# A change to a kernel

A Trainium2 kernel in raw Bass. Each change is traced through the code before it is run; then its result is given, and at the end why.

## The inputs

From the reference program:

~~~python
kernel_name = 'mk_gnn_preln_d4_gnn_r32_cd8cd6'
~~~

The reference program's inputs, by name, type and shape:

~~~text
x: float32 [3125, 128]
src: int32 [100000]
dst: int32 [100000]
edge_attr_16: float32 [100000, 16]
edge_attr_3: float32 [100000, 3]
L0_gnn_W_msg1: float32 [259, 128]
L0_gnn_b_msg1: float32 [128]
L0_gnn_W_msg2: float32 [128, 128]
L0_gnn_b_msg2: float32 [128]
L0_gnn_W_gate: float32 [256, 128]
L0_gnn_b_gate: float32 [128]
L0_gnn_W_upd1: float32 [256, 128]
L0_gnn_b_upd1: float32 [128]
L0_gnn_W_upd2: float32 [128, 128]
L0_gnn_b_upd2: float32 [128]
L0_gnn_ln_gamma: float32 [128]
L0_gnn_ln_beta: float32 [128]
L1_gnn_Ws: float32 [5, 128, 128]
L1_gnn_bs: float32 [5, 128]
L1_gnn_ews: float32 [5, 128, 16]
L1_gnn_ebs: float32 [5, 128]
L2_gnn_W1: float32 [128, 256]
L2_gnn_a1_src: float32 [256]
L2_gnn_a1_dst: float32 [256]
L2_gnn_b1: float32 [256]
L2_gnn_W2: float32 [256, 128]
L2_gnn_a2_src: float32 [128]
L2_gnn_a2_dst: float32 [128]
L2_gnn_b2: float32 [128]
L3_gnn_W: float32 [128, 128]
L3_gnn_att: float32 [4, 64]
~~~

## The kernel

This version passes the check below. Parts that the changes do not touch are left out, as marked.

~~~python
import concourse.bass as bass
from concourse import mybir
from contextlib import ExitStack
N, D, E = 3125, 128, 100000
P = 125
NT = N // P
EP = 128
ET = 4
CE = EP * ET
NC = 196
TILES = NC * ET
WD = 25
# ... lines 13 to 32 left out
AX = mybir.AxisListType
RMAX = bass.bass_isa.ReduceOp.max
class Serial:
    def __init__(self, eng, sem, base=0):
        self.eng, self.sem, self.base, self.n = eng, sem, base, 0
    def __call__(self, ins):
        self.n += 1
        ins.then_inc(self.sem, 1)
        self.eng.wait_ge(self.sem, self.base + self.n)
# ... lines 42 to 45 left out
def prepare(nc, t, a, keep):
    with ExitStack() as ctx:
        sb = lambda n, s, d: ctx.enter_context(nc.sbuf_tensor("A_" + n, s, d))
        pb = lambda n, s, d: ctx.enter_context(nc.psum_tensor("A_" + n, s, d))
        sem = lambda n: ctx.enter_context(nc.semaphore("A_" + n))
        two = lambda n, s, d: [sb(f"{n}{u}", s, d) for u in range(2)]
        CT = keep["CT_all"]
# ... lines 53 to 59 left out
        hT = two("hT", [D, 4 * P], F32)
# ... lines 61 to 75 left out
        psC = pb("psC", [EP, 512], F32)
        (wloads, wc_in, feat_in, src_in, dst_in, last_in, iotas, chain, var_ready, std_ready, shift_ready, h_ready, hT_ps, hT_ready, pq_ps,
         p_ready, q_based, q_hi, q_rest, q_mid, q_ready, left_ready, cnt_ready, row_ready, row_stored, leave_ready, leave_stored, one_ready,
         stored, tabled, zeroed, feat_hi, feat_rest, feat_mid, feat_lo, feat_stored, wp_ready, pad_stored) = (sem(n) for n in (
# ... lines 80 to 83 left out
        x_in = [sem(f"x_in{u}") for u in range(B)]
        pq_stored = [sem(f"pq_stored{u}") for u in range(2)]
        h_stored = [sem(f"h_stored{u}") for u in range(B)]
# ... lines 87 to 91 left out
        def _(sp):
# ... lines 93 to 101 left out
            for g in range(G):
# ... lines 103 to 106 left out
                sp.dma_start(tiles(t["P"], g), p_out[g % 2][:, 0:n, :]).then_inc(pq_stored[g % 2], 16)
# ... lines 108 to 110 left out
                for m in range(3):
                    sp.dma_start(tiles(t["Q"][m, 0:N, :], g), q_part[m][g % 2][:, 0:n, :]).then_inc(pq_stored[g % 2], 16)
            for m in range(3):
                sp.dma_start(t["Q"][m, N:N + 3 * WD, :], q_part[m][(G - 1) % 2][0:3 * WD, 0, :]).then_inc(pad_stored, 16)
# ... lines 115 to 122 left out
        def _(pool):
            i = nc.gpsimd.iota
            kw = dict(allow_small_or_imprecise_dtypes=True)
            i(edges_of[:, :], pattern=[[WD, NW - 1]], base=WD, channel_multiplier=0, **kw).then_inc(iotas, 1)
            i(step_id[:, :], pattern=[[1, STEPS]], base=0, channel_multiplier=0, **kw).then_inc(iotas, 1)
            i(chunk_id[:, :], pattern=[[HP, 2]], base=0, channel_multiplier=1, **kw).then_inc(iotas, 1)
            i(keep["rowid"][:, :], pattern=[[0, 1]], base=0, channel_multiplier=1, **kw).then_inc(iotas, 1)
            i(keep["iota_key"][:, :], pattern=[[1, HOT]], base=0, channel_multiplier=0, **kw).then_inc(iotas, 1)
            i(keep["iota_d"][:, :], pattern=[[1, WD]], base=0, channel_multiplier=0, **kw).then_inc(iotas, 1)
            for s in range(8, ROOM // 2):
                nc.gpsimd.memset(CT[:, 2 * s * N:2 * (s + 1) * N].bitcast(F32), 0.0).then_inc(iotas, 1)
            pool.wait_ge(iotas, 6 + ROOM // 2 - 8)
        @block.scalar
        def _(act):
# ... lines 137 to 158 left out
            def root(g):
                i0, n = groups[g]
                act.wait_ge(var_ready, g + 1)
                nc.scalar.activation(dev[:, 3, i0:i0 + n], dev[:, 2, i0:i0 + n], ACT.Sqrt).then_inc(std_ready, 1)
# ... lines 163 to 194 left out
            for g in range(G):
# ... lines 196 to 198 left out
                if g < 4:
                    for s in (2 * g, 2 * g + 1):
                        nc.scalar.copy(CT[:, 2 * s * N:2 * (s + 1) * N].bitcast(F32), zero_from).then_inc(zeroed, 1)
# ... lines 202 to 214 left out
            nc.scalar.copy(room[:, 0:N], zero_from).then_inc(zeroed, 1)
            nc.scalar.copy(room[:, N:(3 * N + 1) // 2], zero_from[:, 0:(N + 1) // 2]).then_inc(zeroed, 1)
# ... lines 217 to 246 left out
        def _(dve):
# ... lines 248 to 261 left out
            def spread(g):
# ... lines 263 to 266 left out
                v.scalar_tensor_tensor(out=dev[:, 1, c], in0=mv[:, c, 0], scalar=-1.0, in1=dev[:, 0, c], op0=ALU.mult, op1=ALU.mult).then_inc(shift_ready, 1)
            def turned(g):
# ... lines 269 to 272 left out
                v.tensor_copy(hT[g % 2][:, 0:w_], psT[g % 2][:, 0:w_]).then_inc(hT_ready, 1)
# ... lines 274 to 297 left out
            def leaves():
# ... lines 299 to 310 left out
                v.tensor_scalar(keep["lo"][:], dst[:], float(-HALF_N), None, ALU.add).then_inc(row_ready, 1)
# ... lines 312 to 328 left out
                link(v.tensor_scalar(keep["base"][0:3 * WD, :], keep["far"][0:3 * WD, :], float(WD), float(-HALF_N), ALU.mult, ALU.add))
# ... lines 330 to 335 left out
            def edge_tables():
# ... lines 337 to 343 left out
                v.scalar_tensor_tensor(out=key, in0=four(win[:]), scalar=float(WD), in1=place, op0=ALU.mult, op1=ALU.add).then_inc(tabled, 1)
# ... lines 345 to 366 left out
def edge_loop(nc, t, a, keep):
    with ExitStack() as ctx:
        sb = lambda n, s, d: ctx.enter_context(nc.sbuf_tensor("B_" + n, s, d))
        pb = lambda n, s, d: ctx.enter_context(nc.psum_tensor("B_" + n, s, d))
        sem = lambda n: ctx.enter_context(nc.semaphore("B_" + n))
        two = lambda n, s, d: [sb(f"{n}{u}", s, d) for u in range(2)]
        V = 4
        U = 2 * V
        KQ = 3 * WD
        K = KQ + 27
        CT = keep["CT_all"][:, 0:NT * N].rearrange("p (s d) -> p s d", d=N)
# ... lines 378 to 381 left out
        hT = [sb(f"hT{u}", [K, CE], BF16) for u in range(V)]
# ... lines 383 to 387 left out
        psC = [[pb(f"psC{u}{b}", [EP, 512], F32) for b in range(2)] for u in range(2)]
        psG = [pb(f"psG{u}", [WD, 512], F32) for u in range(2)]
        four_in = [sem(f"four_in{u}") for u in range(2)]
        feat_in = [sem(f"feat_in{u}") for u in range(V)]
        sums_stored = [sem(f"sums_stored{u}") for u in range(2)]
        landed = keep["landed"]
        (fixed, primed, rel_ready, hT_ready, hot_ready, q_ps, c_ps, g_ps, pre_ready, relu_done, c_out, g_out, p_ready, attr_used, go) = (sem(n) for n in (
# ... lines 395 to 415 left out
        def _(sp):
# ... lines 417 to 419 left out
            def body(k, u, i):
                f, b = u % V, u // V
                c = chunk(sp, k)
                if f == 0:
                    sp.wait_ge(q_ps, k + V)
                    sp.wait_ge(attr_used, k + V)
                    sp.dma_start(place[b][:], row_v[:, bass.ds(c * CE, V * CE)].broadcast_to([KQ, V * CE])).then_inc(four_in[b], 16)
# ... lines 427 to 430 left out
                    sp.dma_start(attr[b][:], a["attr16"][:, bass.ds(c, V), :, :]).then_inc(four_in[b], 16)
                sp.wait_ge(q_ps, k + 5)
                sp.dma_start(hT[f][KQ:K, :], feat_v[:, bass.ds(c * CE, CE)]).then_inc(feat_in[f], 16)
# ... lines 434 to 452 left out
        def _(dve):
# ... lines 454 to 463 left out
            def prepare_step(k, u, i):
                b, f, j = u % 2, u % V, u // V
                c = chunks[u] = chunk(dve, k)
                v.tensor_scalar(rel[b][:], keep["ab"][:, bass.ds(c, 1), :].squeeze(1), keep["far"][:, bass.ds(k, 1)], None, ALU.subtract).then_inc(rel_ready, 1)
# ... lines 468 to 472 left out
                v.tensor_scalar(hT[f][0:KQ, :], place[j][:, bass.ds(at * CE, CE)], keep["base"][0:KQ, bass.ds(k, 1)], keep["rowmod"][0:KQ, :], ALU.subtract, ALU.is_equal).then_inc(hT_ready, 1)
# ... lines 474 to 479 left out
                dve.wait_ge(g_ps, k + 1)
                v.tensor_tensor(hot_d[f][:], keep["iota_d"][:].unsqueeze(1).broadcast_to([EP, ET, WD]),
                                rel[b][:, ET:2 * ET].unsqueeze(2).broadcast_to([EP, ET, WD]), ALU.is_equal).then_inc(hot_ready, 1)
                v.tensor_copy(msg[f][:, :, 1:AW], attr[j][:, bass.ds(at, 1), :, :].squeeze(1)).then_inc(attr_used, 1)
            def add(k, u, i):
# ... lines 485 to 488 left out
                v.tensor_tensor(msg[f][:, :, 17:MW], psE[b][:], pg[:, bass.ds(c % RING, 1), :, :].squeeze(1), ALU.add).then_inc(pre_ready, 1)
# ... lines 490 to 499 left out
        def _(act):
# ... lines 501 to 506 left out
            def take_sums(k, u, i, c, c0):
                b, f, j = u % 2, u % V, u // V
                at = 0 if f == 0 else ahead(f + c0, c)
                act.wait_ge(g_ps, k + 5)
                nc.scalar.activation(prev[b][:], psG[b][:, 0:MW], ACT.Copy, scale=keep["same"][0:WD, bass.ds(k + 1, 1)])
                nc.scalar.copy(sums[j][:, bass.ds(at, 1), :].squeeze(1), psG[b][:, 0:MW]).then_inc(g_out, 1)
# ... lines 513 to 517 left out
            def body(k, u, i):
# ... lines 519 to 521 left out
                for s in range(2):
                    act.wait_ge(c_ps, k * 2 + s + 5)
                    s0, n = s * HALF[0], HALF[s]
                    nc.scalar.copy(CT[:, s0:s0 + n, bass.ds(w * WD, WD)], psC[b][s][:, 0:n * WD].rearrange("p (s d) -> p s d", d=WD)).then_inc(c_out, 1)
# ... lines 526 to 536 left out
        def _(pe):
            pe.sem_inc(q_ps, 2 * V)
            pe.sem_inc(c_ps, 4)
            pe.sem_inc(g_ps, 4)
# ... lines 541 to 554 left out
            def counts(k, u):
# ... lines 556 to 558 left out
                for s in range(2):
# ... lines 560 to 564 left out
                    nc.tensor.matmul(psC[b][s][:, 0:n * WD], keep["ident16"][:], CT[:, s0:s0 + n, bass.ds(w * WD, WD)], start=False, stop=True).then_inc(c_ps, 1)
            def sum_up(k, u):
# ... lines 567 to 571 left out
                nc.tensor.matmul(psG[b][:, 0:MW], keep["ident32"][0:WD, 0:WD], prev[1 - b][:], start=False, stop=True).then_inc(g_ps, 1)
# ... lines 573 to 583 left out
def node_update(nc, t, a, keep):
    with ExitStack() as ctx:
        sb = lambda n, s, d: ctx.enter_context(nc.sbuf_tensor("C_" + n, s, d))
        pb = lambda n, s, d: ctx.enter_context(nc.psum_tensor("C_" + n, s, d))
        sem = lambda n: ctx.enter_context(nc.semaphore("C_" + n))
        two = lambda n, s, d: [sb(f"{n}{u}", s, d) for u in range(2)]
        B = 3
        GC = 4 * P
        groups = [(g, min(4, NT - g)) for g in range(0, NT, 4)]
        G = len(groups)
        CT = keep["CT"]
# ... lines 595 to 602 left out
        hT, gate, new = two("hT", [D, GC], F32), two("gate", [D, GC], F32), two("new", [D, GC], F32)
# ... lines 604 to 606 left out
        psH, psS, psU, psG, psV = (pb(n, [D, 512], F32) for n in ("psH", "psS", "psU", "psG", "psV"))
        psX = pb("psX", [AW, 512], F32)
        psO = [pb(f"psO{u}", [P, 4, D], F32) for u in range(2)]
        (loads, wT_ps, wT_out, w_ps, w_out, turned, hT_out, u_ps, g_ps, up_out, gate_out, v_ps, new_ready, back_ps, shift1, normed1,
         x_based, x_ready, shift2, h_ready, chain, diag, sT_out, eT_out, x_in, x_stored, var1, std1, var2, std2) = (sem(n) for n in (
            "loads", "wT_ps", "wT_out", "w_ps", "w_out", "turned", "hT_out", "u_ps", "g_ps", "up_out", "gate_out", "v_ps", "new_ready",
            "back_ps", "shift1", "normed1", "x_based", "x_ready", "shift2", "h_ready", "chain", "diag", "sT_out", "eT_out", "x_in", "x_stored", "var1", "std1", "var2", "std2"))
        s_in = [sem(f"s_in{u}") for u in range(2)]
        ext_stored = [sem(f"ext_stored{u}") for u in range(2)]
        h_in, h_stored = [sem(f"h_in{u}") for u in range(2)], [sem(f"h_stored{u}") for u in range(B)]
# ... lines 617 to 621 left out
        def _(sp):
            def load(g):
# ... lines 624 to 626 left out
                sp.dma_start(s[g % 2][:, 0:groups[g][1], :], tiles(t["S"][0:N, :], g)).then_inc(s_in[g % 2], 16)
# ... lines 628 to 665 left out
        def _(pe):
# ... lines 667 to 670 left out
            nc.tensor.matmul(psG[0:1, 0:2 * D], bm2[:], wa[:].rearrange("p k n -> p (k n)"), start=True, stop=True).then_inc(w_ps, 1)
# ... lines 672 to 721 left out
        def _(act):
# ... lines 723 to 727 left out
            def take(g):
# ... lines 729 to 732 left out
                if g >= 2:
                    act.wait_ge(g_ps, g - 1)
                    act.wait_ge(new_ready, g - 1)
                nc.scalar.copy(hT[g % 2][:, 0:w], psH[:, 0:w]).then_inc(hT_out, 1)
# ... lines 737 to 739 left out
            def root(g, k, ready, done):
                if 0 <= g < G:
                    i0, n = groups[g]
                    act.wait_ge(ready, g + 1)
                    nc.scalar.activation(dev[:, k, 1, i0:i0 + n], dev[:, k, 0, i0:i0 + n], ACT.Sqrt).then_inc(done, 1)
# ... lines 745 to 763 left out
            for g in range(G + 2):
                take(g + 1)
                if g < G:
# ... lines 767 to 771 left out
                    act.wait_ge(g_ps, g + 1)
                    if g >= 2:
                        act.wait_ge(new_ready, g - 1)
                    nc.scalar.activation(gate[g % 2][:, 0:w], psG[:, 0:w], ACT.Sigmoid, bias=bg[:]).then_inc(gate_out, 1)
# ... lines 776 to 780 left out
        def _(dve):
            link = Serial(dve, chain)
# ... lines 783 to 787 left out
            v.tensor_copy(wd[:], psG[0:1, 0:2 * D].rearrange("p (k n) -> p k n", n=D)).then_inc(w_out, 1)
# ... lines 789 to 797 left out
            def spread(g, k, done, ready):
                if 0 <= g < G:
# ... lines 800 to 802 left out
                    link(v.reciprocal(dev[:, k, 3, c], dev[:, k, 1, c]))
                    v.scalar_tensor_tensor(out=dev[:, k, 2, c], in0=mv[:, k, 0:n, 0], scalar=-1.0, in1=dev[:, k, 3, c], op0=ALU.mult, op1=ALU.mult).then_inc(ready, 1)
# ... lines 805 to 808 left out
            def second(g):
# ... lines 810 to 814 left out
                link(v.tensor_tensor(og, og, gamma[:].unsqueeze(1).broadcast_to([P, n, D]), ALU.mult))
# ... lines 816 to 819 left out
            def take(g):
                if g < G:
                    w = groups[g][1] * P
                    dve.wait_ge(turned, g + 1)
                    if g:
                        dve.wait_ge(g_ps, g)
                    v.tensor_copy(sT[:, 0:w], psS[:, 0:w]).then_inc(sT_out, 1)
            take(0)
            for g in range(G + 2):
                take(g + 1)
                if g < G:
# ... lines 831 to 835 left out
                    link(v.scalar_tensor_tensor(out=new[g % 2][:, c], in0=psV[:, c], scalar=bu2[:], in1=hT[g % 2][:, c], op0=ALU.add, op1=ALU.subtract))
                    dve.wait_ge(gate_out, g + 1)
                    link(v.tensor_tensor(new[g % 2][:, c], new[g % 2][:, c], gate[g % 2][:, c], ALU.mult))
                    v.tensor_tensor(new[g % 2][:, c], new[g % 2][:, c], hT[g % 2][:, c], ALU.add).then_inc(new_ready, 1)
                first(g - 1)
                second(g - 2)
                spread(g - 1, 0, std1, shift1)
                spread(g - 2, 1, std2, shift2)
def sage(nc, t, a, keep):
    with ExitStack() as ctx:
        sb = lambda n, s, d: ctx.enter_context(nc.sbuf_tensor("D_" + n, s, d))
        pb = lambda n, s, d: ctx.enter_context(nc.psum_tensor("D_" + n, s, d))
        sem = lambda n: ctx.enter_context(nc.semaphore("D_" + n))
        L, NB, XB = 5, 3, 3
# ... lines 850 to 856 stand in the diff
        W, ewW, va = sb("W", [D, L, D], F32), sb("ewW", [EB, L, D], F32), sb("va", [D, 2], F32)
        ew = early[0:EXT, 0:640].rearrange("p (l n) -> p l n", n=D)
        ewT = early[:, 640:640 + L * EB].rearrange("p (l e) -> p l e", e=EB)
        b, sel = early[0:1, 1280:1920], early[0:1, 1920:2016]
        W1T, av = early[:, 2048:2304].rearrange("p (k n) -> p k n", n=D), early[:, 2304:2308].rearrange("p (k n) -> p k n", n=2)
# ... lines 862 to 867 stand in the diff
        psC = pb("psC", [D, 512], F32)
        (loads, ew_ps, ewT_out, ewW_ps, ewW_out, va_ps, va_out, ext_in, z_ready, sums, turned, hT_ready, g_ps, p0, rest_ready, p1,
# ... lines 870 to 875 stand in the diff
        LAST = (L - 1) * NT
        block = ctx.enter_context(nc.Block())
        @block.sync
        def _(sp):
            for u, (g, n) in enumerate(h_groups):
                sp.dma_start(ha[:, g:g + n, 1:D + 1], rows(t["h"])[:, g:g + n, :]).then_inc(h_in[u], 16)
# ... lines 882 to 899 left out
        def _(pe):
            def turn(n):
                if n < NT:
                    pe.wait_ge(h_in[n // 5], 16)
                    of = ha[:, n, 1:D + 1]
                elif n < M:
                    pe.wait_ge(z_ready, n - NT + 1)
                    of = z[:, (n - NT) % NB, :]
                else:
                    pe.wait_ge(h_ready, n - M + 1)
                    of = ha[:, n - M, 1:D + 1]
                if n >= 2:
                    pe.wait_ge(hT_ready, n - 1)
                nc.tensor.transpose(psT[n % 2][:, 0:P], of, keep["ident32"][:]).then_inc(turned, 1)
            def product(n):
                l, j = n // NT, n % NT
                pe.wait_ge(hT_ready, n + 1)
                if n >= M:
                    nc.tensor.matmul(psC[0:P, 2 * j:2 * j + 2], hT[:, n % 2, :], va[:], start=True, stop=True).then_inc(g_ps, 1)
                    return
                if n >= 2:
                    pe.wait_ge(rest_ready, n - 1)
                nc.tensor.matmul(psG[n % 2][:, 0:D], hT[:, n % 2, :], W[:, l, :], start=True, stop=True).then_inc(g_ps, 1)
            pe.wait_ge(loads, 16 * 9)
            for l in range(L):
                last = nc.tensor.transpose(psB[0][:, l * 32:l * 32 + EXT], ew[:, l, :], keep["ident32"][0:EXT, 0:EXT])
            last.then_inc(ew_ps, 1)
# ... lines 927 to 932 stand in the diff
                    turn(n + 1)
                product(n)
                if n == 1:
# ... lines 936 to 942 left out
            pe.wait_ge(va_out, 1)
            pe.wait_ge(ext_in, 48)
            for m in range(M):
# ... lines 946 to 953 left out
                for s in range(NT):
                    if i == 0:
                        pe.wait_ge(parts_ready, l * NT + s + 1)
                    last = nc.tensor.matmul(to[0:P, 0:SP3], CT[:, s * N + i * P:s * N + (i + 1) * P], parts[l % 2][:, s, :], start=s == 0, stop=s == NT - 1)
# ... lines 958 to 965 left out
            for n in (M + NT - 2, M + NT - 1):
# ... lines 967 to 969 left out
        def _(act):
# ... lines 971 to 979 left out
            def turned_out(n):
                act.wait_ge(turned, n + 1)
                if n >= 2:
                    act.wait_ge(g_ps, n - 1)
                nc.scalar.activation(hT[:, n % 2, :], psT[n % 2][:, 0:P], ACT.Relu).then_inc(hT_ready, 1)
            def split(n):
                l, j = n // NT, n % NT
                turned_out(n)
                act.wait_ge(g_ps, n + 1)
                to = parts[l % 2]
                if l:
                    nc.scalar.activation(to[:, j, 0:D], psG[n % 2][:, 0:D], ACT.Identity, scale=rdeg[:, j:j + 1]).then_inc(p0, 1)
                else:
# ... lines 993 to 998 stand in the diff
                act.wait_ge(var_ready, j + 1)
                nc.scalar.activation(dev[:, 1, j:j + 1], dev[:, 0, j:j + 1], ACT.Sqrt).then_inc(sd_ready, 1)
                act.wait_ge(norm_ready, j + 1)
                nc.scalar.activation(ha[:, j, 1:D + 1], x[:, j % XB, :], ACT.Relu, bias=dev[:, 3, j:j + 1], scale=dev[:, 2, j:j + 1]).then_inc(h_ready, 1)
                if j:
                    turned_out(M + j - 1)
            turned_out(M + NT - 1)
        @block.vector
        def _(dve):
            link = Serial(dve, chain)
# ... lines 1009 to 1013 left out
            v.memset(ha[:, :, 0:1], 1.0).then_inc(consts, 1)
            dve.wait_ge(ew_ps, 1)
            for k in range(3):
                last = v.tensor_copy(ewT[:, :, 32 * k:32 * k + EXT], psB[0][:, 0:L * 32].rearrange("p (l e) -> p l e", e=32)[:, :, 0:EXT])
# ... lines 1018 to 1023 stand in the diff
                l, j = n // NT, n % NT
                to, r = parts[l % 2], rest[:, n % 2, :]
                dve.wait_ge(p0, n + 1)
                if l:
                    v.scalar_tensor_tensor(out=r, in0=psG[n % 2][:, 0:D], scalar=rdeg[:, j:j + 1], in1=to[:, j, 0:D], op0=ALU.mult, op1=ALU.subtract).then_inc(rest_ready, 1)
                else:
                    v.tensor_tensor(r, psG[n % 2][:, 0:D], to[:, j, 0:D], ALU.subtract).then_inc(rest_ready, 1)
                dve.wait_ge(p1, n + 1)
                v.tensor_tensor(to[:, j, 2 * D:3 * D], r, to[:, j, D:2 * D], ALU.subtract).then_inc(parts_ready, 1)
            for n in range(NT):
                split(n)
                if n == 2:
# ... lines 1036 to 1041 stand in the diff
                    dve.wait_ge(turned, m - NB + NT + 1)
                v.tensor_reduce(z[:, m % NB, :], psB[m % NB][0:P, 0:SP3].rearrange("p (k n) -> p n k", k=3), AX.X, ALU.add).then_inc(z_ready, 1)
                if m < LAST:
                    split(m + NT)
# ... lines 1046 to 1050 left out
                v.scalar_tensor_tensor(out=xj, in0=z[:, m % NB, :], scalar=rdeg[:, j:j + 1], in1=xj, op0=ALU.mult, op1=ALU.add).then_inc(x_ready, 1)
                dve.wait_ge(x_ready, j + 1)
                link(v.bn_stats(stats[:], xj))
                link(v.bn_aggr(mv[:], stats[:]))
                v.tensor_scalar(dev[:, 0, j:j + 1], mv[:, 1:2], EPS, None, ALU.add).then_inc(var_ready, 1)
# ... lines 1056 to 1061 stand in the diff
    with ExitStack() as ctx:
        sb = lambda n, s, d: ctx.enter_context(nc.sbuf_tensor(f"{name}_{n}", s, d))
        pb = lambda n, s, d: ctx.enter_context(nc.psum_tensor(f"{name}_{n}", s, d))
        sem = lambda n: ctx.enter_context(nc.semaphore(f"{name}_{n}"))
        CB, SLOTS, LEAD = 5, 5, 2
        CW = CB * P
        NCH = NT // CB
        G = NCH * NT
# ... lines 1070 to 1081 stand in the diff
        o, oT = sb("o", [P, 2, D], F32), sb("oT", [D, 2, P], F32)
        psO = [[pb(f"psO{v}{r}", [P, 512], F32) for r in range(2)] for v in range(2)]
        psX = [pb(f"psX{u}", [D, 512], F32) for u in range(4)]
        psT, psR, psZ = (psX[0:2], None, psX[2:4]) if second else (psX[0:1], psX[1], psX[2:3])
        TB, ZB = len(psT), len(psZ)
        (chain, amax, amax_all, masked, turned, mx_out, zeroed, b_ready, b_ps, bT_ready, rows_stored, x_ready, e_ready, w_ready, w_used,
         x_stored, rz_ready, loads, v_ps, v_ready, o_ready, o_turned, oT_out, r_ps, r_out, z_ps, z_out, x_in, x_based, x_new, var_ready,
         sd_ready, norm_ready, cleared) = (sem(n) for n in (
            "chain", "amax", "amax_all", "masked", "turned", "mx_out", "zeroed", "b_ready", "b_ps", "bT_ready", "rows_stored", "x_ready",
            "e_ready", "w_ready", "w_used", "x_stored", "rz_ready", "loads", "v_ps", "v_ready", "o_ready", "o_turned", "oT_out", "r_ps",
            "r_out", "z_ps", "z_out", "x_in", "x_based", "x_new", "var_ready", "sd_ready", "norm_ready", "cleared"))
        row_in, stored = [sem(f"row_in{u}") for u in range(2)], [sem(f"stored{u}") for u in range(2)]
        if second:
# ... lines 1095 to 1101 stand in the diff
            WZ = D + 2
            W1, W2, W2T = sb("W1", [D, 2 * D], F32), sb("W2", [D, 2, WZ], F32), sb("W2T", [D, 2 * D], F32)
            av, b1, r = sb("av", [D, 2], F32), sb("b1", [D, 2], F32), sb("r", [D, 2, 2, P], F32)
            n_loads = 7
        block = ctx.enter_context(nc.Block())
        def place(j):
            return j // 3, (j % 3) * DA
        def due(g, k, step):
            at = g - NT - k
            c, at = at // NT, at % NT
            return c * CB + at // step if at >= 0 and 0 <= c < NCH and at % step == 0 and at // step < CB else None
        def each(g, k, step, do):
            n = due(g, k, step)
            if n is not None:
                do(n)
# ... lines 1117 to 1125 stand in the diff
                    xc = x[:, c * CB:(c + 1) * CB, :]
                    nc.gpsimd.tensor_tensor(xc, xc, b2[:].unsqueeze(1).broadcast_to([P, CB, D]), ALU.add).then_inc(x_based, 1)
                pool.wait_ge(x_based, NCH)
        def store(sp, c):
            sp.wait_ge(x_new, CB * (c + 1))
            sp.dma_start(rows(t["x"])[:, c * CB:(c + 1) * CB, :], x[:, c * CB:(c + 1) * CB, :]).then_inc(x_stored, 16)
            sp.wait_ge(z_out, CB * (c + 1))
            for g in range(HEADS):
                sp.dma_start(rows(t["tab"][g * N:(g + 1) * N, :])[:, c * CB:(c + 1) * CB, :], tab[:, c % 2, :, g * RW:(g + 1) * RW]).then_inc(stored[c % 2], 16)
        @block.sync
        def _(sp):
            if second:
# ... lines 1138 to 1156 left out
            wide = t["b12"].rearrange("(r c j) p -> r c (j p)", r=2, j=CB)
            for c in range(NCH):
# ... lines 1159 to 1162 left out
                if second and c >= 2:
                    store(sp, c - 2)
            if second:
# ... lines 1166 to 1171 left out
        def _(dve):
            link = Serial(dve, chain)
            v = nc.vector
# ... lines 1175 to 1195 stand in the diff
                v.tensor_copy(W[:, HEADS * RW:WZ], psZ[0][:, 0:HEADS])
                v.tensor_copy(W[:, 0:HEADS * RW].rearrange("p (g c) -> p g c", c=RW)[:, :, HC], psZ[0][:, HEADS:2 * HEADS]).then_inc(v_ready, 1)
            else:
                v.tensor_copy(W2[:, :, D:D + 2], psZ[0][:, 0:4].rearrange("p (k n) -> p k n", n=2))
                v.memset(keep["ha2"][:, :, 0:1], 1.0).then_inc(v_ready, 1)
            for g in range(0, NT, 4):
                n = min(4, NT - g)
                b = 2 * ((g // 4) % 2) + 1
                dve.wait_ge(turned, g // 4 + 1)
# ... lines 1205 to 1211 stand in the diff
            dve.wait_ge(b_ps, 1)
            v.tensor_copy(bT[:], psT[0][0:2 * NT, 0:P]).then_inc(bT_ready, 1)
            def argument(g):
# ... lines 1215 to 1222 left out
            def weight(g):
# ... lines 1224 to 1227 left out
                v.scalar_tensor_tensor(out=w[g % SLOTS], in0=w[g % SLOTS], scalar=2.0, in1=CT[:, s * N + c * CW:s * N + (c + 1) * CW], op0=ALU.min, op1=ALU.mult).then_inc(w_ready, 1)
            def inverse(n):
                c = n // CB
                if n % CB == 0:
                    dve.wait_ge(w_used, NT * (c + 1))
                    for k, j in ((0, 3), (1, 2)):
                        last = v.reciprocal(rz[:, c % 2, 3 * k:3 * k + j], psO[c % 2][k][:, 0:j * DA].rearrange("p (j f) -> p j f", f=DA)[:, :, 0])
                    last.then_inc(rz_ready, 1)
            def renew(n):
                c, j = n // CB, n % CB
# ... lines 1238 to 1241 left out
                v.scalar_tensor_tensor(out=x[:, n, :], in0=psO[c % 2][k][:, at + 1:at + DA], scalar=rz[:, c % 2, j:j + 1], in1=x[:, n, :], op0=ALU.mult, op1=ALU.add).then_inc(x_new, 1)
# ... lines 1243 to 1245 left out
                if j == CB - 1:
                    v.tensor_scalar(dev[:, 0, :], mv[:, :, 1], EPS, None, ALU.add).then_inc(var_ready, 1)
            def scales(n):
                c = n // CB
                if n % CB == 0:
                    dve.wait_ge(sd_ready, c + 1)
                    if c:
                        dve.wait_ge(o_ready, CB * c)
                    link(v.reciprocal(dev[:, 2, :], dev[:, 1, :]))
                    v.scalar_tensor_tensor(out=dev[:, 3, :], in0=mv[:, :, 0], scalar=-1.0, in1=dev[:, 2, :], op0=ALU.mult, op1=ALU.mult).then_inc(norm_ready, 1)
            def columns(n):
                c = n // CB
                if n % CB == 0:
                    dve.wait_ge(z_out, CB * (c + 1))
                    got = tab[:, c % 2, :, :]
                    v.tensor_copy(keep["ai"][:, :, c * CB:(c + 1) * CB], got[:, :, HEADS * RW:WZ].rearrange("p j g -> p g j"))
                    v.tensor_copy(keep["aj"][:, :, c * CB:(c + 1) * CB], got[:, :, 0:HEADS * RW].rearrange("p j (g f) -> p g j f", f=RW)[:, :, :, HC]).then_inc(cleared, 1)
            for g in range(LEAD):
                argument(g)
            for g in range(ENDS):
# ... lines 1266 to 1268 left out
                if second:
# ... lines 1270 to 1273 left out
        def _(act):
# ... lines 1275 to 1287 left out
            def root(n):
                if n % CB == 0:
                    act.wait_ge(var_ready, n // CB + 1)
                    nc.scalar.activation(dev[:, 1, :], dev[:, 0, :], ACT.Sqrt).then_inc(sd_ready, 1)
# ... lines 1292 to 1298 left out
            def turned_out(n):
                act.wait_ge(o_turned, n + 1)
                if n >= 2:
                    act.wait_ge(z_ps if second else r_ps, n - 1)
# ... lines 1303 to 1310 left out
            def rows_out(n):
                act.wait_ge(z_ps, n + 1)
                z = psZ[n % ZB][0:P, 0:WZ]
                if second:
# ... lines 1315 to 1318 left out
                    nc.scalar.copy(tab[:, c % 2, j, :], z).then_inc(z_out, 1)
                else:
                    nc.scalar.copy(keep["ha2"][:, n, 1:1 + WZ], z).then_inc(z_out, 1)
# ... lines 1322 to 1334 left out
        def _(pe):
# ... lines 1336 to 1356 left out
            def sums(g):
# ... lines 1358 to 1360 left out
                if s == 0:
                    if c >= 2:
                        pe.wait_ge(x_new if second else o_ready, CB * (c - 1))
# ... lines 1364 to 1403 left out
def top_attention(nc, t, a, keep):
    with ExitStack() as ctx:
        sb = lambda n, s, d: ctx.enter_context(nc.sbuf_tensor("F3_" + n, s, d))
        pb = lambda n, s, d: ctx.enter_context(nc.psum_tensor("F3_" + n, s, d))
        sem = lambda n: ctx.enter_context(nc.semaphore("F3_" + n))
        CT = keep["CT"]
# ... lines 1410 to 1433 left out
        (chain, turned, aj_out, aj_stored, row_in, signs, d_ready, key_ps, key_out, picked, idx_ready, mixed, z_ready, e_ready, o_ready, o_stored) = (
            sem(n) for n in ("chain", "turned", "aj_out", "aj_stored", "row_in", "signs", "d_ready", "key_ps", "key_out", "picked", "idx_ready",
                             "mixed", "z_ready", "e_ready", "o_ready", "o_stored"))
        gathered = [sem(f"gathered{u}") for u in range(2)]
        block = ctx.enter_context(nc.Block())
        @block.sync
        def _(sp):
# ... lines 1441 to 1443 left out
            def load_row(h):
                if h:
                    sp.wait_ge(signs, NT * h)
                sp.dma_start(row[:], t["aj"][h * N:(h + 1) * N].partition_broadcast(EP)).then_inc(row_in, 16)
# ... lines 1448 to 1511 left out
        def _(dve):
# ... lines 1513 to 1555 left out
            def mix(G):
# ... lines 1557 to 1565 left out
                v.tensor_reduce(o[G % 2][:], got_[0:P, :, 0:HC].rearrange("p (q i) c -> p q c i", i=TOP), AX.X, ALU.add).then_inc(o_ready, 1)
# ... lines 1567 to 1571 left out
            for T in range(TILES_ALL):
# ... lines 1573 to 1579 left out
                v.tensor_scalar(index[0:P, s], f, float(g * N), None, ALU.add).then_inc(idx_ready, 1)
# ... lines 1581 to 1587 left out
def finish(nc, t, a, out):
    with ExitStack() as ctx:
        sb = lambda n, s, d: ctx.enter_context(nc.sbuf_tensor("Z_" + n, s, d))
        sem = lambda n: ctx.enter_context(nc.semaphore("Z_" + n))
        x, y, e = sb("x", [P, NT, D], F32), sb("y", [P, NT, D], F32), sb("e", [P, NT, D], F32)
        loads, low, e_ready, chain, ready, stored = (sem(n) for n in ("loads", "low", "e_ready", "chain", "ready", "stored"))
        block = ctx.enter_context(nc.Block())
# ... lines 1595 to 1606 left out
        def _(dve):
            link = Serial(dve, chain)
# ... lines 1609 to 1621 left out
def program(nc, a, out):
    dram = lambda n, s, d: nc.dram_tensor(n, s, d, kind="Internal").ap()
    t = {
        "P": dram("P_rows", (N, D), F32), "Q": dram("Q_parts", (3, N + 3 * WD, D), BF16), "wq": dram("feature_weights", (27, D), BF16),
        "x": dram("x_rows", (N, D), F32), "h": dram("h_rows", (N, D), F32), "y": dram("y_rows", (N, D), F32), "b12": dram("target_bounds", (2 * NT, P), F32),
        "ext": dram("edge_sums", (EXT, N), F32), "tab": dram("head_rows", (HEADS * N, RW), F32),
        "S": dram("target_sums", (N + 3 * WD, MW), F32), "row": dram("edge_targets", ((NC + 3) * CE,), F16), "feat": dram("feature_parts", (3, 3, 3, TILES * EP), BF16), "leave": dram("chunk_leaves", (NC,), I32), "aj": dram("a_j", (HEADS * N,), F32),
    }
    with ExitStack() as ctx:
        sb = lambda n, s, d: ctx.enter_context(nc.sbuf_tensor(n, s, d))
        keep = {
            "ident32": sb("ident32", [EP, EP], F32), "ident16": sb("ident16", [EP, EP], F16),
            "CT_all": sb("counts_T", [EP, NT * N + 1], F16),
            "landed": [ctx.enter_context(nc.semaphore(f"landed{u}")) for u in range(2)],
        }
        keep["CT"] = keep["CT_all"][0:P, 0:NT * N]
        with ExitStack() as early:
            se = lambda n, s, d: early.enter_context(nc.sbuf_tensor(n, s, d))
            keep.update({
                "iota_key": se("iota_key", [EP, HOT], F16), "iota_d": se("iota_d", [EP, WD], F32),
                "rowid": se("rowid", [EP, 1], F32),
                "rowmod": se("rowmod", [EP, 1], F32), "base": se("base", [EP, STEPS], F32), "far": se("far", [EP, STEPS], F32), "same": se("same", [EP, STEPS + 1], F32), "ab": se("ab", [EP, NC, 2 * ET], F32),
# ... lines 1644 to 1646 left out
            keep["chunk_of"], keep["leave"] = keep["base"][96:97, :].bitcast(I32), keep["same"][96:97, 0:NC].bitcast(I32)
# ... lines 1648 to 1650 left out
        keep["ident32"], keep["ident16"] = keep["ident32"][0:P, 0:P], keep["ident16"][0:P, 0:P]
        keep["ai_flat"] = sb("ai", [P, HEADS * NT], F32)
        keep["ai"] = keep["ai_flat"][:].rearrange("p (g j) -> p g j", j=NT)
# ... lines 1654 to 1659 stand in the diff
            attend(nc, t, a, keep, "E2", False)
            attend(nc, t, a, keep, "E4", True)
        top_attention(nc, t, a, keep)
# ... lines 1663 to 1668 left out
def kernel(**inputs):
# ... lines 1670 to 1699 left out
    out = nc.dram_tensor("out_x", (N, D), _mybir.dt.float32, kind="ExternalOutput").ap()
# ... lines 1701 to 1703 left out
~~~

## The check

Each version is built for the chip and then run in the instruction-level simulator with its race detector on. The run must end, and the outputs must be finite and agree with the reference within bounds. A version can fail by a data race, a semaphore race, a deadlock, NaN or inf, wrong values, a read of memory that it has not written, or a refusal by the build. The simulator fills memory that was never written with NaN and refuses most reads of bytes that still belong to an earlier tile.

## Change 1, to the kernel above

~~~diff
--- before.py
+++ after.py
@@ -850,7 +850,7 @@
         M, SP3 = L * NT, 3 * D
         EB, ES = 82, (NT + 2) // 3
         CT, ha = keep["CT"], keep["ha"]
-        parts_all = [sb(f"parts{u}", [D, NT * SP3], BF16) for u in range(2)]
+        parts_all = [sb("parts0", [D, NT * SP3], BF16), keep["spare"]]
         parts = [p[0:P, :].rearrange("p (j n) -> p j n", n=SP3) for p in parts_all]
         early = parts_all[1][:].bitcast(F32)
         ext = sb("ext", [EB, ES, P], F32)
@@ -862,6 +862,7 @@
         deg, rdeg = sb("deg", [P, NT], F32), sb("rdeg", [P, NT], F32)
         z, hT, rest = sb("z", [P, NB, D], F32), sb("hT", [D, 2, P], F32), sb("rest", [P, 2, D], F32)
         x = sb("x", [P, XB, D], F32)
+        acc, bound, pos, square = keep["acc"], keep["bound"], sb("pos", [P, 2], F32), early[:, 2312:2312 + P]
         stats, mv, dev = sb("stats", [P, 6], F32), sb("mv", [P, 2], F32), sb("dev", [P, 4, NT], F32)
         psB = [pb(f"psB{u}", [D, 512], F32) for u in range(NB)]
         psT, psG = [pb(f"psT{u}", [D, 512], F32) for u in range(2)], [pb(f"psG{u}", [P, 512], F32) for u in range(2)]
@@ -870,6 +871,7 @@
          parts_ready, x_ready, var_ready, sd_ready, norm_ready, h_ready, consts, chain) = (sem(n) for n in (
             "loads", "ew_ps", "ewT_out", "ewW_ps", "ewW_out", "va_ps", "va_out", "ext_in", "z_ready", "sums", "turned", "hT_ready", "g_ps",
             "p0", "rest_ready", "p1", "parts_ready", "x_ready", "var_ready", "sd_ready", "norm_ready", "h_ready", "consts", "chain"))
+        square_ready, bound_ps, bound_sq, bound_root = (sem(n) for n in ("square_ready", "bound_ps", "bound_sq", "bound_root"))
         h_groups = [(g, min(5, NT - g)) for g in range(0, NT, 5)]
         h_in = [sem(f"h_in{u}") for u in range(len(h_groups))]
         x_in, x_stored = [sem(f"x_in{u}") for u in range(XB)], [sem(f"x_stored{u}") for u in range(XB)]
@@ -927,6 +929,8 @@
             for k in range(2):
                 last = nc.tensor.matmul(psC[:, 0:2], W1T[:, k, :], av[:, k, :], start=k == 0, stop=k == 1)
             last.then_inc(va_ps, 1)
+            pe.wait_ge(square_ready, 1)
+            nc.tensor.matmul(psC[0:P, 64:65], square, early[:, 2440:2441], start=True, stop=True).then_inc(bound_ps, 1)
             turn(0)
             for n in range(NT):
                 if n + 1 < NT:
@@ -993,6 +997,8 @@
                     nc.scalar.copy(to[:, j, 0:D], psG[n % 2][:, 0:D]).then_inc(p0, 1)
                 act.wait_ge(rest_ready, n + 1)
                 nc.scalar.copy(to[:, j, D:2 * D], rest[:, n % 2, :]).then_inc(p1, 1)
+            act.wait_ge(bound_sq, 1)
+            nc.scalar.activation(bound[:, 1:2], bound[:, 0:1], ACT.Sqrt).then_inc(bound_root, 1)
             for n in range(M):
                 split(n)
             for j in range(NT):
@@ -1018,6 +1024,15 @@
             last.then_inc(ewT_out, 1)
             dve.wait_ge(va_ps, 1)
             v.tensor_copy(va[:], psC[:, 0:2]).then_inc(va_out, 1)
+            dve.wait_ge(va_out, 1)
+            link(v.memset(early[:, 2440:2441], float(D) * 1.001))
+            link(v.memset(square, 1.0))
+            v.tensor_scalar(square, square, va[:, 0:1], va[:, 0:1], ALU.mult, ALU.mult).then_inc(square_ready, 1)
+            dve.wait_ge(bound_ps, 1)
+            v.tensor_scalar(bound[:, 0:1], psC[0:P, 64:65], 1e-30, None, ALU.max).then_inc(bound_sq, 1)
+            dve.wait_ge(bound_root, 1)
+            link(v.reciprocal(bound[:, 2:3], bound[:, 1:2]))
+            link(v.tensor_scalar(bound[:, 3:4], bound[:, 2:3], 0.25, None, ALU.mult))
             link(v.tensor_scalar(deg[:], deg[:], 1.0, None, ALU.add))
             link(v.reciprocal(rdeg[:], deg[:]))
             def split(n):
@@ -1036,6 +1051,12 @@
                     dve.wait_ge(ewW_ps, 1)
                     v.tensor_copy(ewW[:, 0:4, :], psB[1][0:EB, :].rearrange("p (l n) -> p l n", n=D))
                     v.tensor_copy(ewW[:, 4, :], psB[2][0:EB, 0:D]).then_inc(ewW_out, 1)
+            def maxima(j):
+                dve.wait_ge(g_ps, M + j + 1)
+                if j == 0:
+                    link(v.memset(acc, 0.0))
+                link(v.tensor_scalar(pos[:, j % 2:j % 2 + 1], psC[0:P, 2 * j:2 * j + 1], bound[:, 3:4], 0.5, ALU.mult, ALU.add))
+                link(v.scalar_tensor_tensor(out=acc, in0=CT[:, j * N:(j + 1) * N], scalar=pos[:, j % 2:j % 2 + 1], in1=acc, op0=ALU.min, op1=ALU.max))
             for m in range(M):
                 dve.wait_ge(sums, m + 1)
                 if NB <= m < LAST + NB:
@@ -1056,6 +1077,10 @@
                 dve.wait_ge(sd_ready, j + 1)
                 link(v.reciprocal(dev[:, 2, j:j + 1], dev[:, 1, j:j + 1]))
                 v.scalar_tensor_tensor(out=dev[:, 3, j:j + 1], in0=mv[:, 0:1], scalar=-1.0, in1=dev[:, 2, j:j + 1], op0=ALU.mult, op1=ALU.mult).then_inc(norm_ready, 1)
+                if j >= 2:
+                    maxima(j - 2)
+            for j in range(NT - 2, NT):
+                maxima(j)
             dve.wait_ge(g_ps, M + NT)
             v.tensor_copy(ha[:, :, D + 1:D + 3], psC[0:P, 0:2 * NT].rearrange("p (j k) -> p j k", k=2)).then_inc(consts, 1)
 def attend(nc, t, a, keep, name, second):
@@ -1070,12 +1095,13 @@
         DA = D + 1
         ha, CT = keep["ha2" if second else "ha"], keep["CT"]
         a_s, a_d = ha[:, :, DA], ha[:, :, DA + 1]
-        acc = sb("acc", [P, N], F32)
+        acc = keep["acc"]
         w = [acc[:, u * CW:(u + 1) * CW] for u in range(SLOTS)]
         col = sb("col", [P, 8, NT], F32)
         big, pos, as8, as2, mx, m, low = (col[:, n, :] for n in range(7))
         b12, bT = sb("b12", [P, 2 * NT], F32), sb("bT", [2 * NT, P], F32)
         one = sb("one", [P, 8], F32)
+        largest = one[:, 1:2] if second else keep["bound"][:, 1:2]
         zeros = sb("zeros", [P, 512], BF16)
         row = sb("row", [P, 2, 2, CW], F32)
         rz = sb("rz", [P, 2, CB], F32)
@@ -1095,7 +1121,7 @@
             WZ = HEADS * RW + HEADS
             x = keep["ha"][:, :, 0:D]
             WT, W, att, b2 = sb("WT", [D, D], F32), sb("W", [D, WZ], F32), sb("att", [D, 2 * HEADS], F32), sb("b2", [P, D], F32)
-            tab = sb("tab", [P, 2, CB, WZ], F32)
+            tab = keep["spare"][0:P, :].bitcast(F32)[:, N:N + 2 * CB * WZ].rearrange("p (u j f) -> p u j f", u=2, j=CB)
             stats, mv, dev = sb("stats", [P, CB, 6], F32), sb("mv", [P, CB, 2], F32), sb("dev", [P, 4, CB], F32)
             n_loads = 3 + 2 * HEADS
         else:
@@ -1117,9 +1143,9 @@
         ENDS = G + NT + 12
         @block.gpsimd
         def _(pool):
-            pool.wait_ge(amax, 1)
-            nc.gpsimd.partition_all_reduce(one[:, 1:2], one[:, 0:1], P, RMAX).then_inc(amax_all, 1)
             if second:
+                pool.wait_ge(amax, 1)
+                nc.gpsimd.partition_all_reduce(one[:, 1:2], one[:, 0:1], P, RMAX).then_inc(amax_all, 1)
                 pool.wait_ge(x_in, 16)
                 pool.wait_ge(loads, 16 * n_loads)
                 for c in range(NCH):
@@ -1175,21 +1201,22 @@
             v.memset(zeros[:], 0.0).then_inc(zeroed, 1)
             if second:
                 v.memset(att[:], 0.0).then_inc(cleared, 1)
-            link(v.memset(acc[:], 0.0))
-            link(v.tensor_reduce(one[:, 4:5], a_s, AX.X, ALU.max, apply_absolute_value=True))
-            v.tensor_scalar(one[:, 0:1], one[:, 4:5], 1e-30, None, ALU.max).then_inc(amax, 1)
-            dve.wait_ge(amax_all, 1)
-            link(v.reciprocal(one[:, 2:3], one[:, 1:2]))
-            link(v.tensor_scalar(big, a_s, one[:, 2:3], 0.25, ALU.mult, ALU.mult))
-            link(v.tensor_scalar(pos, big, 0.5, None, ALU.add))
             link(v.tensor_scalar(as8, a_s, 0.8, None, ALU.mult))
             link(v.tensor_scalar(as2, a_s, 0.2, None, ALU.mult))
-            base = link.n
-            with dve.Fori(0, NT) as s:
-                step = Serial(dve, chain, base + s)
-                step(v.scalar_tensor_tensor(out=acc[:], in0=CT[:, bass.ds(s * N, N)], scalar=pos[:, bass.ds(s, 1)],
-                                            in1=acc[:], op0=ALU.min, op1=ALU.max))
-            link.n += NT
+            if second:
+                link(v.memset(acc, 0.0))
+                link(v.tensor_reduce(one[:, 4:5], a_s, AX.X, ALU.max, apply_absolute_value=True))
+                v.tensor_scalar(one[:, 0:1], one[:, 4:5], 1e-30, None, ALU.max).then_inc(amax, 1)
+                dve.wait_ge(amax_all, 1)
+                link(v.reciprocal(one[:, 2:3], one[:, 1:2]))
+                link(v.tensor_scalar(big, a_s, one[:, 2:3], 0.25, ALU.mult, ALU.mult))
+                link(v.tensor_scalar(pos, big, 0.5, None, ALU.add))
+                base = link.n
+                with dve.Fori(0, NT) as s:
+                    step = Serial(dve, chain, base + s)
+                    step(v.scalar_tensor_tensor(out=acc, in0=CT[:, bass.ds(s * N, N)], scalar=pos[:, bass.ds(s, 1)],
+                                                in1=acc, op0=ALU.min, op1=ALU.max))
+                link.n += NT
             dve.sem_inc(masked, 1)
             dve.wait_ge(v_ps, 1)
             if second:
@@ -1205,7 +1232,7 @@
                 v.tensor_reduce(mx[:, g:g + n], psX[b][0:P, 0:n * P].rearrange("p (j s) -> p j s", s=P), AX.X, ALU.max).then_inc(mx_out, 1)
             dve.wait_ge(mx_out, (NT + 3) // 4)
             link(v.tensor_scalar(mx, mx, -0.5, 4.0, ALU.add, ALU.mult))
-            link(v.scalar_tensor_tensor(out=mx, in0=mx, scalar=one[:, 1:2], in1=a_d, op0=ALU.mult, op1=ALU.add))
+            link(v.scalar_tensor_tensor(out=mx, in0=mx, scalar=largest, in1=a_d, op0=ALU.mult, op1=ALU.add))
             link(v.scalar_tensor_tensor(out=m, in0=mx, scalar=0.2, in1=mx, op0=ALU.mult, op1=ALU.max))
             v.tensor_tensor(b12[:, 0:NT], a_d, m, ALU.subtract)
             v.scalar_tensor_tensor(out=b12[:, NT:2 * NT], in0=a_d, scalar=0.2, in1=m, op0=ALU.mult, op1=ALU.subtract).then_inc(b_ready, 1)
@@ -1654,6 +1681,9 @@
         keep["aj"] = sb("aj", [P, HEADS, NT], F32)
         with ExitStack() as mid:
             keep["ha"] = mid.enter_context(nc.sbuf_tensor("ha", [P, NT, D + 3], F32))
+            keep["spare"] = mid.enter_context(nc.sbuf_tensor("spare", [D, NT * 3 * D], BF16))
+            keep["acc"] = keep["spare"][0:P, :].bitcast(F32)[:, 0:N]
+            keep["bound"] = mid.enter_context(nc.sbuf_tensor("bound", [P, 4], F32))
             sage(nc, t, a, keep)
             clear_semaphores(nc)
             keep["ha2"] = mid.enter_context(nc.sbuf_tensor("ha2", [P, NT, D + 3], F32))
~~~

### Trace

1. Hunks in order.
 - `parts_all[1]` becomes `keep["spare"]`, [128, 9600] BF16; `early` is its F32 view, 4800 columns.
 - New `acc`, `bound`, `pos`, and `square` = `early[:, 2312:2437]`.
 - Four semaphores: `square_ready`, `bound_ps`, `bound_sq`, `bound_root`.
 - PE: one matmul into `psC[0:P, 64:65]`. ACT: one Sqrt on `bound`. DVE: build `square`, then `bound` columns 0, 2 and 3.
 - DVE: `maxima(j)`, called at `j - 2` in the last layer and twice after the loop.
 - `attend`: `acc` and `tab` come from the spare tensor; `largest` is chosen by `second`; the all-reduce and the mask loop run only when `second`.
 - `program`: allocates `spare` and `bound` in `mid`.

2. Columns of `early`: `ew` 0:640, `ewT` 640:1050, `b` and `sel` 1280:2016, `W1T` and `av` 2048:2308, `square` 2312:2437, the constant 2440. Nothing overlaps. `parts[1]` uses 192 F32 columns per j, so `square` and the constant lie under j = 12, first written at n = 37. DVE is then past `bound_ps` and ACT past `bound_sq`, both after the PE read.

3. The new handshake. DVE: `va_out` wait, two linked memsets, `square_ready`. PE: waits `square_ready`, multiplies, `bound_ps`. DVE: `bound_sq`. ACT: `bound_root`. DVE: reciprocal. Does any link need a later one? PE raises `va_ps` before it waits; ACT waits `bound_sq` before its first `split`, and nothing printed before it on DVE or PE needs that `split`. Each semaphore has one increment to 1. There is no cycle in the printed lines.

4. Same-engine hazards. `va` is read as scalar after `dve.wait_ge(va_out, 1)`; `square` after a linked memset; `bound[:, 1:2]` after `bound_root`; `bound[:, 2:3]` after a link. The Trainium skill's page on VectorE says the DRAIN after every DVE op does not make such a read safe, and every one has its wait.

5. Values. The matmul contracts 128 partitions: 128 × 1.001 × Σ va². `h` is the ReLU of an unscaled layer norm, so ‖h‖² ≤ 128 and |a_s| ≤ the square root. Thus `pos` lies in [0.25, 0.75]. Count 0 gives min 0; count at least 1 gives `pos`, as before. In E2, `mx` is restored by -0.5, ×4, ×`largest`, the same bound in all 125 partitions. This maximum is still the true one up to F32 rounding, because the scale cancels.

6. The `acc` lifetime in sage. `acc` covers F32 columns 0:3125 of `parts[1]`. Its memset is at m = LAST + 2 = 102. Layer 3 (m = 75 to 99) is the last reader of `parts[1]`; `dve.wait_ge(sums, m + 1)` has reached 103, and PE matmuls complete in order. Layer 4 uses `parts[0]`, and no split follows m = 99. ACT's writes to `parts[1]` were waited for through `p1`. The overwrite is ordered.

7. Waits in `maxima`. At j = 2 DVE waits `g_ps` ≥ 126, product 125. That needs `hT_ready` 126, from `turned_out(125)` in ACT's trip 1, after DVE's `norm_ready` 2. At j = 13 it needs product 136, from ACT's trip 12. After the loop, `maxima(24)` needs 150, the count the passing copy already waits for. ACT can get there without `maxima`. PE's tail handles products 148 and 149; earlier placements are left out, but the printed dependencies show no cycle.

8. Is `psC` shared at one time? `maxima(j-2)` reads column 2(j-2) while product(M+j-1) writes column 2(j-1) of the same bank. That product needs ACT's `turned_out(M+j-1)`, which follows `norm_ready` j+1, raised just before `maxima(j-2)`. The bytes are disjoint, but no semaphore orders this read before that write. Product(M+j) is ordered, since it needs DVE's next trip. The PSUM page says such accesses collide when they coincide.

9. Can they coincide? For middle j, say 13, DVE starts its one-column read directly after the op that raises `norm_ready` 14; `g_ps` 137 is normally met long before. ACT on that same signal must run the ReLU of `ha`, then `turned_out(137)`, and only then can PE write: two activations, each near 0.2 µs or more by the ScalarE page. The read is over by then. At j = 2 the memset of 3125 elements takes microseconds, so product 126 finishes before the read, and product 127 needs DVE's trip 3. After the loop, `maxima(23)` starts behind the 3125-element operation of `maxima(22)`, by which time the last product has probably run. By timing they miss; an order-based bank check would still object.

10. The first `psC` use: column 64 is written after the `va` copy and read after `bound_ps`; the next `psC` write is product M, far behind. `start=True` clears bits, not data, and the final copy takes columns 0:50 only.

11. `attend`. E2 reads `acc` finished by linked writes in sage, with `clear_semaphores` between. E2 drops `amax` and `amax_all`; their shown waits were on Pool and DVE and go together. `one` stays unwritten in E2, and the shown reader now takes `largest`. Left-out readers of `one` cannot be judged. In E4, `tab` starts at F32 column 3125, past `acc`; 1675 columns remain, enough for `WZ` up to 167. `HEADS` and `RW` are left out.

12. Space. Sage swaps one 19200-byte tensor for the same size and adds 16 + 8 bytes. `CT_all` 156252, `ha` 13100, two parts 38400, identities 768 and sage's shown locals of about 15356 already give nearly 224 KB in the passing code. E2 grows by 6716 bytes: 156252 + 768 + 26200 + 19200 and about 19.7 KB of locals is about 222.1 KB before `ai` and `aj`, which sage carries too. It stays below what sage already takes.

13. Weighing. The handshake, aliasing and arithmetic close. The riskiest new access is the `psC` read in `maxima`: ordered for its bytes by `dve.wait_ge(g_ps, M + j + 1)`, and separated in time from the neighbouring bank write by ACT's two activations. A pass is forecast, with a PSUM bank conflict as the main alternative.

Verdict before the run: it passes the check (chance of passing: 62 in 100).

### Result

The version failed with a data race.

~~~text
PsumBankConflict: PSUM bank conflict (core 0): DVE READ(D_psC) and the earlier PE WRITE(D_psC) both use PSUM bank 7, partitions 0-31, and nothing orders them: the earlier instruction is PE instruction #9277 and engine DVE is only synchronized with PE instructions through #9257.
Prior Instruction I-15749 :  PE Matmult wait:S[D_hT_ready]>=127 out=[dt.float32@D_psC_set+2:[[512, 125], [1, 2]]] in=[dt.float32@D_va_set:[[2, 128], [1, 2]], dt.float32@D_hT_set:[[250, 128], [1, 125]]] start_tensor_calc=True stop_tensor_calc=True tile_size=(128, 128) tile_position=(0, 0)  update:S[D_g_ps]++1
Current Instruction I-18385 : DVE TensorScalarPtr wait:S[D_chain]>=19 out=[dt.float32@D_pos_set:[[2, 125], [1, 1]]] in=[dt.float32@D_psC_set:[[512, 125], [1, 1]], dt.float32@bound_set+3:[[4, 125], [1, 1]], 0.5] op0=AluOpType.mult reverse0=False op1=AluOpType.add reverse1=False apply_transpose=False is_tensor_scalar_addr=False is_scalar_tensor_tensor=False is_tensor_tensor_scan=False negate_second_output=False  update:S[D_chain]++1
~~~

## Trying a fix

Step 8 found this; step 9 excused it by timing. `maxima(0)` reads `D_psC` column 0 after product 125, while product 126, PE #9277, writes column 2 in bank 7. The repair must wait for every product already released, including 149 during the last three calls.

~~~diff
--- before.py
+++ after.py
@@ -1053,5 +1053,5 @@
                     v.tensor_copy(ewW[:, 4, :], psB[2][0:EB, 0:D]).then_inc(ewW_out, 1)
             def maxima(j):
-                dve.wait_ge(g_ps, M + j + 1)
+                dve.wait_ge(g_ps, M + (j + 2 if j < NT - 3 else NT))
                 if j == 0:
                     link(v.memset(acc, 0.0))
~~~

In trip j the wait covers product M+j-1; product M+j needs the next trip's `norm_ready`, so the linked read precedes it. From `maxima(22)` on, all 150 products are finished. The risk is a deadlock through left-out PE lines, but `norm_ready` is raised first, and ACT needs nothing later from DVE for these products. A hidden fault in E2 or E4 remains possible; a pass is more likely. Chance of passing: 80 in 100.

The patched version passed the check.

The run confirms that the longer wait closes the reported conflict and that its counts can be reached, which rested partly on left-out PE lines; the patched version was not run on a chip. The wait cures the fault: each read follows every product that could otherwise meet it. In exchange, up to j = 23 `maxima(j)` also waits for the next product, and `maxima(22)` for the next two. The passing run shows no other fault in E2 or E4.

## Why change 1 failed

The deciding rule, in the message and in the Trainium skill's page on PSUM, is order per bank and quadrant, not per byte. The original kernel read these products only after `dve.wait_ge(g_ps, M + NT)`, when every one had completed. A chip is exposed too: the page says an overlapping read mostly gets wrong data and raises an error. Whether these two meet in time on a chip was not tested.

The trace in hindsight. Step 8 reached the cause: "The bytes are disjoint, but no semaphore orders this read before that write."

Step 9 then put estimated durations in place of order, "By timing they miss", although it added that "an order-based bank check would still object". Step 13 forecast a pass anyway. The unchecked assumption was that elapsed time could count as order, when the stated check runs a race detector. The printed waits decide it: neither side waits for the other.

Step 13 also says the two are kept apart by "ACT's two activations". For the reported pair, step 9's own account was different: the long `memset` lets the product finish first. Either way it is a guess about speed.

Step 8's "Product(M+j) is ordered, since it needs DVE's next trip" fails at j = 24. There is no next DVE trip: `turned_out(149)` follows ACT's loop, and no printed wait held product(149) behind `maxima(22)`. The post-loop `maxima(23)` had the same gap. The patched version closes both by waiting for all 150 products from `maxima(22)` on.

To carry over. When a PSUM read moves from after a whole series of matmuls to inside it, check that waits, directly or through other engines, order each read against every matmul into the same bank and quadrant, even at other columns. Estimated durations do not supply that order.
